# A change to a kernel

A Trainium2 kernel in raw Bass. Each change is traced through the code before it is run; then its result is given, and at the end why.

## The inputs

The reference program's inputs, by name, type and shape:

~~~text
x: float32 [32, 128, 128]
ctx_1024: float32 [32, 128, 128]
L0_xattn_Wq: float32 [128, 128]
L0_xattn_bq: float32 [128]
L0_xattn_Wk: float32 [128, 128]
L0_xattn_bk: float32 [128]
L0_xattn_Wv: float32 [128, 128]
L0_xattn_bv: float32 [128]
L0_xattn_Wo: float32 [128, 128]
L0_xattn_bo: float32 [128]
L0_ffn_conf_w: float32 [8, 128]
L0_ffn_conf_b: float32 [8]
L0_ffn_gate_w: float32 [8, 512, 128]
L0_ffn_up_w: float32 [8, 512, 128]
L0_ffn_down_w: float32 [8, 128, 512]
L0_ffn_wealth: float32 [8]
~~~

## The kernel

This version passes the check below. Parts that the changes do not touch are left out, as marked.

~~~python
from contextlib import ExitStack
import concourse.bass as bass
from concourse import mybir
ALU = mybir.AluOpType
ACT = mybir.ActivationFunctionType
AX_X = mybir.AxisListType.X
F32 = mybir.dt.float32
F16 = mybir.dt.float16
BF16 = mybir.dt.bfloat16
U32 = mybir.dt.uint32
# ... lines 11 to 17 stand in the diff
    E, _, I3 = w_pack.shape
    I = I3 // 3
    H, HD = 16, D // 16
    UB = 4
    UNITS = NB // UB
    UT = UB * L
# ... lines 24 to 30 stand in the diff
    NT = NB * L
    TB = 2
    TT = TB * P
    REGION = NT + TT
    ROW = D + 2
    TILES = (NT * TOP + E * (TT - 1)) // TT
# ... lines 37 to 39 left out
    with ExitStack() as ctx:
        def sb(name, shape, dt=F32):
            return ctx.enter_context(nc.sbuf_tensor(name, shape, dt))
        def sem(name):
            return ctx.enter_context(nc.semaphore(name))
        ident = sb("ident", [P, P])
# ... lines 46 to 52 stand in the diff
        eps = sb("eps", [P, UB])
        carrier = sb("carrier", [P, 5])
        iota8 = sb("iota8", [P, E])
        qk_s = sb("qk_s", [P, 2 * P + 2])
        Wk_s, Wq_s, bk_c, bq_c = qk_s[:, 0:P], qk_s[:, P:2 * P], qk_s[:, 2 * P:2 * P + 1], qk_s[:, 2 * P + 1:2 * P + 2]
        vo_s = sb("vo_s", [P, 4 * P + 3 * E])
        Wv_s, Wo_s, bv_b, bo_b = (vo_s[:, k * P:(k + 1) * P] for k in range(4))
        confT, cb_b, wealth_b = (vo_s[:, 4 * P + k * E:4 * P + (k + 1) * E] for k in range(3))
        bq_neg, bk_neg = sb("bq_neg", [P, 1]), sb("bk_neg", [P, 1])
        bq_one, bk_one = sb("bq_one", [P, 1]), sb("bk_one", [P, 1])
        x_all = sb("x_all", [P, NB, P])
        cT = [sb(f"cT{i}", [P, NCH, 2, CH]) for i in range(2)]
# ... lines 65 to 69 left out
        shift1 = sb("shift1", [P, UB])
        xhat = sb("xhat", [P, UB, P])
        xT = sb("xT", [P, UT])
# ... lines 73 to 88 stand in the diff
        ve2 = sb("ve2", [P, UB])
        nm2 = sb("nm2", [P, UB])
# ... lines 91 to 93 left out
        x2T = sb("x2T", [P, UT])
        conf = sb("conf", [P, UB, E])
        conf_e = sb("conf_e", [P, UB, E])
# ... lines 97 to 105 left out
        before = sb("before", [P, E], BF16)
        earlier = sb("earlier", [P, P], BF16)
# ... lines 108 to 140 left out
        xg_halves = xg[:].rearrange("p k s r -> p (k s r)").bitcast(F16).rearrange("p (k s r) -> p k s r", k=4, s=TB)
        xgT = sb("xgT", [P, 2, 2, TT], F16)
        y_to = sb("y_to", [P, 4, TB], U32)
        y_scale = sb("y_scale", [P, 4, TB])
        silu = sb("silu", [P, 2, HC * TT])
# ... lines 146 to 159 stand in the diff
        const_dve = sem("const_dve")
        x_loaded = [sem(f"x_loaded{i}") for i in range(2)]
# ... lines 162 to 164 left out
        mv1_done = sem("mv1_done")
        ve1_done = sem("ve1_done")
# ... lines 167 to 173 stand in the diff
        k_ps = sem("k_ps")
        v_ps = sem("v_ps")
# ... lines 176 to 194 stand in the diff
        ao_ps = sem("ao_ps")
        x1_done = sem("x1_done")
# ... lines 197 to 208 left out
        lg_ps = sem("lg_ps")
        lg_done = sem("lg_done")
        lg_exp = sem("lg_exp")
# ... lines 212 to 219 left out
        rows_to_done = sem("rows_to_done")
# ... lines 221 to 240 left out
        y_loaded = [sem(f"y_loaded{i}") for i in range(UNITS)]
        sum_done = sem("sum_done")
        out_done = sem("out_done")
        stored = sem("stored")
# ... lines 245 to 251 stand in the diff
                body(i * 2 + 1, 1)
                body(i * 2 + 2, 0)
            body(UNITS - 1, (UNITS - 1) % 2)
        def tiles(engine, step, ahead=0):
# ... lines 256 to 266 left out
        def first(u):
            return isinstance(u, int) and u == 0
        def last(u):
            return isinstance(u, int) and u == UNITS - 1
        @block.sync
        def _(sp):
# ... lines 273 to 297 left out
            for e in range(E):
                at = sp.value_load(pad_at[0:1, e:e + 1], min_val=e * REGION, max_val=e * REGION + NT)
# ... lines 300 to 302 left out
            def load_tile(i, k):
                at = sp.value_load(row_at[0:1, bass.ds(i, 1)], min_val=0, max_val=E * REGION)
# ... lines 305 to 315 left out
            for u in range(UNITS):
                sp.wait_ge(out_done, u + 1)
                sp.dma_start(out_tok[:, bass.ds(u * UB, UB), :], x_all[:, bass.ds(u * UB, UB), :]).then_inc(stored, 16)
            sp.wait_ge(stored, 16 * UNITS)
        @block.gpsimd
        def _(pool):
            n_made = [0]
            def made(ins):
                ins.then_inc(const_made, 1)
                n_made[0] += 1
                pool.wait_ge(const_made, n_made[0])
            def rstd(mv_done, mv, ve, nm, ve_done, rs, rs_done, shift, shift_done, u):
                pool.wait_ge(mv_done, UB * (u + 1))
                pool.tensor_tensor(nm[:], zero[:], mv[:, :, 0], ALU.subtract).then_inc(ve_done, 1)
                pool.tensor_tensor(ve[:], mv[:, :, 1], eps[:], ALU.add).then_inc(ve_done, 1)
                pool.wait_ge(ve_done, 2 * u + 2)
                pool.tensor_tensor(rs[:], ve[:], minus_half[:], ALU.pow).then_inc(rs_done, 1)
                pool.wait_ge(rs_done, u + 1)
# ... lines 334 to 350 stand in the diff
                pool.wait_ge(row_hi_done, u + 1)
                for s in range(TOP):
                    pool.tensor_tensor(row_halves[:, :, s, D:2 * D], x2hat[par][:], row_halves[:, :, s, 0:D], ALU.subtract).then_inc(row_lo_done, 1)
                if not first(u):
                    pool.wait_ge(id_next, u)
                pool.tensor_tensor(token_rows[:, :, :, D + 1], pair_id[:], unit_start[:], ALU.add).then_inc(row_id_done, 1)
            def dispatch(u, batches):
                if 0 in batches:
                    pool.wait_ge(row_lo_done, TOP * (u + 1))
                    pool.wait_ge(weights_done, TOP * (u + 1))
                    pool.wait_ge(rows_to_done, u + 1)
                    pool.wait_ge(row_id_done, u + 1)
                    pool.tensor_tensor(unit_start[:], unit_start[:], unit_ids[:], ALU.add).then_inc(id_next, 1)
                for b in batches:
                    for s in range(TOP):
                        pool.indirect_dma_start(by_expert, bass.IndirectOffsetOnAxis(ap=rows_to[:, s, b:b + 1], axis=0),
                                                token_rows[:, b, s, :], None).then_inc(dispatched, 16)
            def body(u, par):
                if not last(u):
                    front(u + 1)
                if not first(u):
# ... lines 372 to 384 stand in the diff
            made(pool.affine_select(ident[:], ones[:], [[1, P]], ALU.is_equal, 0.0, base=0, channel_multiplier=-1))
            made(pool.memset(minus_half[:], -0.5))
# ... lines 387 to 402 stand in the diff
            made(pool.affine_select(earlier[:], ones_b[:], [[1, P]], ALU.is_gt, 0.0, base=0, channel_multiplier=-1))
            made(pool.iota(region[:], [[REGION, E]], base=0, channel_multiplier=0, allow_small_or_imprecise_dtypes=True))
            made(pool.iota(pair_id[:], [[TOP * L, UB], [1, TOP]], base=0, channel_multiplier=TOP, allow_small_or_imprecise_dtypes=True))
            made(pool.iota(tile_no[:], [[1, SLOTS]], base=0, channel_multiplier=0, allow_small_or_imprecise_dtypes=True))
            made(pool.memset(before[:], 0.0))
            made(pool.memset(unit_ids[:], float(TOP * UT)))
# ... lines 409 to 418 stand in the diff
                body(i * 2, 0)
                body(i * 2 + 1, 1)
            body(UNITS - 2, 0)
            body(UNITS - 1, 1)
            dispatch(UNITS - 2, range(UB // 2))
# ... lines 424 to 427 left out
            def tile_step(i, k):
                if at_least(i, 1):
                    pool.wait_ge(y_done, TB * i)
                if before_end(i):
# ... lines 432 to 434 left out
                    pool.tensor_tensor(y_scale[:, k, :], xg[:, k, :, D], ones[:, 0:TB], ALU.mult).then_inc(y_to_done, 1)
# ... lines 436 to 444 left out
        def _(act):
            def weights(u, par, m):
                act.wait_ge(w_loaded[par], 16 * (u // 2) + 16)
                act.activation(w_hi[:, bass.ds(u * (3 * I) + m * I, I)], w_raw[par][:, m, :], ACT.Copy, scale=WSCALE).then_inc(whi_done, 1)
            def norm(dst, u, rs, shift, done):
                for b in range(UB):
                    act.activation(dst[:, b, :], x_all[:, bass.ds(u * UB + b, 1), :].rearrange("p o d -> p (o d)"),
                                   ACT.Identity, bias=shift[:, b:b + 1], scale=rs[:, b:b + 1]).then_inc(done, 1)
            def front_norm(u):
                act.wait_ge(shift1_done, u + 1)
                if not first(u):
                    act.wait_ge(xT_ps, u)
                norm(xhat, u, rstd1, shift1, xhat_done)
            def tail_norm(u, par):
                act.wait_ge(shift2_done, u + 1)
                norm(x2hat[par], u, rstd2, shift2, x2hat_done)
            def front_copy_x(u):
                act.wait_ge(xT_ps, u + 1)
                act.activation(xT[:], bank[0][:], ACT.Copy).then_inc(xT_copied, 1)
            def front_exp(u, m):
                ps, ready, bneg = ((bank[1], k_ps, bk_neg), (bank[0], q_ps, bq_neg))[m]
                act.wait_ge(ready, u + 1)
# ... lines 467 to 492 stand in the diff
            def tail_rows(u, par):
                act.wait_ge(x2hat_done, UB * (u + 1))
                if not first(u):
# ... lines 496 to 529 stand in the diff
                    tail_rows(u - 1, 1 - par)
            front_norm(0)
            front_copy_x(0)
# ... lines 533 to 544 stand in the diff
            tail_exp1(UNITS - 1)
            tail_rows(UNITS - 1, (UNITS - 1) % 2)
            tail_exp2(UNITS - 1)
            def results(i, kk):
# ... lines 549 to 552 left out
                for s in range(TB):
                    act.activation(y_sb[:, kk, s, :], bank[6 + kk % 2][:, s * P:(s + 1) * P], ACT.Copy,
                                   scale=y_scale[:, kk, s:s + 1]).then_inc(y_done, 1)
            def tile_step(i, k):
                if before_end(i):
                    for q in range(2):
# ... lines 559 to 561 left out
                        act.activation(silu[:, q, :], bank[q][:], ACT.Silu, scale=1.0 / WSCALE).then_inc(silu_done, 1)
# ... lines 563 to 575 left out
        def _(dve):
# ... lines 577 to 600 left out
            def elu_k(u, par):
                dve.wait_ge(exp_done, 2 * u + 1)
                dve.scalar_tensor_tensor(kT[:], bank[1][:], bk_one[:], expn[:, 0, :], ALU.add, ALU.max).then_inc(qk_done, 1)
# ... lines 604 to 632 stand in the diff
                for b in range(UB):
                    cols = slice(b * L, (b + 1) * L)
# ... lines 635 to 667 stand in the diff
                    ins.then_inc(router, 1)
                    step[0] = step[0] + 1
                    if wait:
                        dve.wait_ge(router, step[0])
                dve.wait_ge(lg_exp, u + 1)
# ... lines 673 to 679 left out
                dve.tensor_tensor(vdiff[:], top[:, :, 1], top[:, :, 0], ALU.subtract).then_inc(vdiff_done, 1)
                for b in range(UB):
                    done(dve.max_index(topi[:, b, :], top[:, b, :], bids[:, b, :]), wait=(b == UB - 1))
                for s in range(TOP):
                    done(dve.tensor_tensor(hot[:, s], iota8[:].unsqueeze(1).to_broadcast([P, UB, E]),
                                           topi[:, :, s:s + 1].to_broadcast([P, UB, E]), ALU.is_equal), wait=(s == 1))
                done(dve.tensor_tensor(chosen[:], hot[:, 0], hot[:, 1], ALU.add))
            def tail_weights(u):
# ... lines 688 to 697 left out
                dve.tensor_scalar(token_rows[:, :, 0, D], wts[:], 1.0 / WSCALE, None, ALU.mult).then_inc(weights_done, 1)
                dve.scalar_tensor_tensor(token_rows[:, :, 1, D], wts[:], 1.0 / WSCALE, vexp[:], ALU.mult, ALU.mult).then_inc(weights_done, 1)
            def tail_place(u):
                dve.wait_ge(rank_ps, u + 1)
                dve.tensor_tensor(rank[:], bank[7][:, 64:64 + UB * E].rearrange("p (b e) -> p b e", b=UB),
                                  region[:].unsqueeze(1).to_broadcast([P, UB, E]), ALU.add).then_inc(placing, 1)
                dve.tensor_reduce(chosen_sum[:], chosen[:].rearrange("p b e -> p e b"), AX_X, ALU.add).then_inc(placing, 1)
                dve.wait_ge(placing, 3 * u + 2)
                dve.tensor_tensor(place[:], hot[:], rank[:].unsqueeze(1).to_broadcast([P, TOP, UB, E]), ALU.mult).then_inc(placing, 1)
                dve.tensor_tensor(before[:], before[:], chosen_sum[:], ALU.add).then_inc(before_done, 1)
                dve.wait_ge(placing, 3 * u + 3)
                with nc.allow_low_precision(reason="a row's number is a whole number, exact in any of the types"):
                    dve.tensor_reduce(rows_to[:], place[:], AX_X, ALU.add).then_inc(rows_to_done, 1)
            def weights(u, par, m):
                dve.wait_ge(whi_done, 3 * u + m + 1)
                cols = bass.ds(u * (3 * I) + m * I, I)
                dve.scalar_tensor_tensor(w_lo[:, cols], w_raw[par][:, m, :], WSCALE, w_hi[:, cols], ALU.mult, ALU.subtract).then_inc(wlo_done, 1)
            def body(u, par):
                if not first(u):
# ... lines 717 to 758 stand in the diff
            for b_c, b_n, b_1 in ((bk_c, bk_neg, bk_one), (bq_c, bq_neg, bq_one)):
                dve.tensor_scalar(b_n[:], b_c, -1.0, None, ALU.mult).then_inc(const_dve, 1)
                dve.tensor_scalar(b_1[:], b_c, 1.0, None, ALU.add).then_inc(const_dve, 1)
            for i in range(2):
                dve.memset(Vexp[i][:], 0.0)
            dve.wait_ge(const_made, N_MADE)
            dve.tensor_reduce(headmask[:], headsel[:].rearrange("p r j -> p j r"), AX_X, ALU.add).then_inc(const_dve, 1)
# ... lines 766 to 782 stand in the diff
            n_table = [0]
            def entry(ins):
                ins.then_inc(table, 1)
# ... lines 786 to 789 left out
            dve.tensor_tensor(pad_at[:], count[:], region[0:1, :], ALU.add).then_inc(pad_at_done, 1)
# ... lines 791 to 836 left out
            for u in range(UNITS):
                dve.wait_ge(y_loaded[u], 16)
                xu = x_all[:, u * UB:(u + 1) * UB, :]
                dve.tensor_tensor(xu, xu, y_back[u % 2][:, u // 2, :, 0, :], ALU.add).then_inc(sum_done, 1)
                dve.wait_ge(sum_done, u + 1)
                dve.tensor_tensor(xu, xu, y_back[u % 2][:, u // 2, :, 1, :], ALU.add).then_inc(out_done, 1)
        @block.tensor
        def _(pe):
# ... lines 845 to 924 stand in the diff
                for b in range(UB):
                    ins = pe.transpose(bank[7][:, b * L:(b + 1) * L], x2hat[par][:, b, :], ident[:])
# ... lines 927 to 934 stand in the diff
                if not first(u):
                    pe.wait_ge(before_done, u)
                ps = bank[7][:, 64:64 + UB * E]
                pe.matmul(ps, earlier[:], chosen[:].rearrange("p b e -> p (b e)"), start=True, stop=False, skip_group_check=True)
                for b in range(UB - 1):
                    pe.matmul(ps[:, (b + 1) * E:].rearrange("p (n e) -> p n e", e=E), ones_b[:],
                              chosen[:, b:b + 1, :].to_broadcast([P, UB - 1 - b, E]), start=False, stop=False, skip_group_check=True)
                pe.matmul(ps.rearrange("p (b e) -> p b e", b=UB), ones_b[:], before[:].unsqueeze(1).to_broadcast([P, UB, E]),
                          start=False, stop=True, skip_group_check=True).then_inc(rank_ps, 1)
# ... lines 944 to 983 stand in the diff
            front_transpose_x(0)
# ... lines 985 to 995 stand in the diff
            tail_x2(UNITS - 1, (UNITS - 1) % 2)
            tail_logits(UNITS - 1)
            tail_rank(UNITS - 1)
            pe.wait_ge(before_done, UNITS)
            pe.matmul(bank[7][:, 96:96 + E], ones_b[:], before[:], start=True, stop=True).then_inc(count_ps, 1)
            def transposes(i, k):
# ... lines 1002 to 1004 left out
                for half in range(2):
                    for s in range(TB):
                        at = half * TB + s
                        ins = pe.transpose(bank[4 + k % 2][:, at * (P // 2):(at + 1) * (P // 2)].bitcast(F16),
                                           xg_halves[:, k % 4, s, half * P:(half + 1) * P], ident_h[:])
                ins.then_inc(xgT_ps, 1)
            def gate_up(i, k, col):
                pe.wait_ge(xgT_copied, i + 1)
                x_hi, x_lo = xgT[:, k % 2, 0, :], xgT[:, k % 2, 1, :]
                for q in range(2):
                    if at_least(i, 1):
                        pe.wait_ge(hid_done, 2 * i + q - 1)
                    for m, ready in ((0, gate_ps), (1, up_ps)):
                        for c in range(HC):
                            ps = bank[2 * m + q][:, c * TT:(c + 1) * TT]
# ... lines 1020 to 1022 left out
                            ins = pe.matmul(ps, w_lo[:, w], x_hi, start=False, stop=True, skip_group_check=True)
                        ins.then_inc(ready, 1)
            def down(i, k, col):
# ... lines 1026 to 1028 left out
                for c in range(IC):
                    w = bass.ds(col + (2 * I + c * P), P)
                    for s in range(TB):
                        ps = bank[6 + k % 2][:, s * P:(s + 1) * P]
# ... lines 1033 to 1035 left out
                        ins = pe.matmul(ps, hid_lo[:, k % 2, q, h], w_hi[:, w], start=False, stop=(c == IC - 1), skip_group_check=True)
# ... lines 1037 to 1066 left out
def kernel(**inputs):
# ... lines 1068 to 1073 left out
    half = length // 2
    def rows(name):
# ... lines 1076 to 1098 left out
~~~

## The check

Each version is built for the chip and then run in the instruction-level simulator with its race detector on. The run must end, and the outputs must be finite and agree with the reference within bounds. A version can fail by a data race, a semaphore race, a deadlock, NaN or inf, wrong values, a read of memory that it has not written, or a refusal by the build. The simulator fills memory that was never written with NaN and refuses most reads of bytes that still belong to an earlier tile.

## Change 1, to the kernel above

~~~diff
--- before.py
+++ after.py
@@ -11,7 +11,6 @@
 I32 = mybir.dt.int32
 P = 128
 WSCALE = 64.0
-KSCALE = 16.0
 EPS = 1e-5
 def attention_moe_kernel(nc, x_tok, ctx_dup, qk_pack, vo_pack, w_pack, out_tok):
     L, NB, D = x_tok.shape
@@ -24,7 +23,8 @@
     CH = 64
     NCH = UB * L // CH
     RG = 4
-    NBLK = 2 * RG
+    RJ = 2 * RG
+    SPAN = L + CH
     IC = I // P
     HC = IC // 2
     TOP = 2
@@ -46,7 +46,6 @@
         causal = sb("causal", [P, CH])
         headmask = sb("headmask", [P, 4])
         headsel = sb("headsel", [P, RG, 4])
-        blockdiag = sb("blockdiag", [P, P])
         ones = sb("ones", [P, P])
         minus_half = sb("minus_half", [P, UB])
         zero = sb("zero", [P, UB])
@@ -73,16 +72,10 @@
         expn = sb("expn", [P, 2, UT])
         qT = [sb(f"qT{i}", [P, UT]) for i in range(2)]
         kT = sb("kT", [P, UT])
-        q_hi, q_lo = ([sb(f"{n}{i}", [P, UT], F16) for i in range(2)] for n in ("q_hi", "q_lo"))
-        k_hi, k_lo = (sb(n, [P, UT], F16) for n in ("k_hi", "k_lo"))
-        k_scaled, q_scaled = (sb(n, [P, UT]) for n in ("k_scaled", "q_scaled"))
-        Khi, Klo = ([sb(f"{n}{i}", [P, NCH, 4, CH], F16) for i in range(2)] for n in ("Khi", "Klo"))
-        Vexp = [sb(f"Vexp{i}", [P, NCH, RG, 2, 32]) for i in range(2)]
-        Vtok = sb("Vtok", [CH, UB, P])
-        Ktok = sb("Ktok", [CH, UB, P])
-        state = [sb(f"state{i}", [P, UB, P]) for i in range(2)]
+        Kexp = [sb(f"Kexp{i}", [P, NCH, 4, CH]) for i in range(2)]
+        Vexp = [sb(f"Vexp{i}", [P, NCH, RJ, 32]) for i in range(2)]
         Z = sb("Z", [P, UT])
-        Pm = sb("Pm", [P, 4, UT])
+        Pm = sb("Pm", [P, 2, RJ, SPAN])
         oT = sb("oT", [P, UT])
         stats2 = sb("stats2", [P, UB, 6])
         mv2 = sb("mv2", [P, UB, 2])
@@ -146,14 +139,18 @@
         silu_warm = sb("silu_warm", [P, 1])
         hid = sb("hid", [P, 2, HC * TT])
         hid_hi = sb("hid_hi", [P, 2, 2, HC * TT], F16)
-        hid_lo = Klo[0][:].rearrange("p c j s -> p (c j s)").rearrange("p (k q t) -> p k q t", k=2, q=2)
+        hid_lo = Kexp[0][:].rearrange("p c j s -> p (c j s)").bitcast(F16)[:, 0:4 * HC * TT].rearrange("p (k q t) -> p k q t", k=2, q=2)
         y_sb = sb("y_sb", [P, 4, TB, P])
         BACK = UNITS // 2 * UB * TOP * P
         y_back = [w[:, 0:2 * BACK].bitcast(F32).rearrange("p (u b s d) -> p u b s d", u=UNITS // 2, b=UB, s=TOP)
                   for w in (w_hi, w_lo)]
         by_expert = nc.dram_tensor("by_expert", (E * REGION + TT, ROW), F32, kind="Internal").ap()
         by_token = nc.dram_tensor("by_token", (NT * TOP, D), F32, kind="Internal").ap()
-        bank = [ctx.enter_context(nc.psum_tensor(f"bank{i}", [P, 512], F32)) for i in range(8)]
+        low_banks = [ctx.enter_context(nc.psum_tensor(f"bank{i}", [P, 512], F32)) for i in range(2)]
+        scores4 = ctx.enter_context(nc.psum_tensor("scores4", [P, RG, 512], F32))
+        high_banks = [ctx.enter_context(nc.psum_tensor(f"bank{i}", [P, 512], F32)) for i in range(6, 8)]
+        bank = [b[:] for b in low_banks] + [scores4[:, r, :] for r in range(RG)] + [b[:] for b in high_banks]
+        score_groups = scores4[:, :, 0:2 * SPAN].rearrange("p r (j t) -> p r j t", j=2)
         qk_loaded = sem("qk_loaded")
         const_loaded = sem("const_loaded")
         const_made = sem("const_made")
@@ -167,7 +164,6 @@
         rstd1_done = sem("rstd1_done")
         shift1_done = sem("shift1_done")
         xhat_done = sem("xhat_done")
-        xb_done = sem("xb_done")
         xT_ps = sem("xT_ps")
         xT_copied = sem("xT_copied")
         q_ps = sem("q_ps")
@@ -176,19 +172,12 @@
         neg_done = sem("neg_done")
         exp_done = sem("exp_done")
         qk_done = sem("qk_done")
-        qkhi_done = sem("qkhi_done")
-        kmask_hi_done = sem("kmask_hi_done")
-        kmask_lo_done = sem("kmask_lo_done")
-        qkscaled_done = sem("qkscaled_done")
-        qklo_done = sem("qklo_done")
+        kexp_done = sem("kexp_done")
         vexp_done = sem("vexp_done")
-        ktok_ps = sem("ktok_ps")
-        ktok_copied = sem("ktok_copied")
-        state_ps = sem("state_ps")
-        state_done = sem("state_done")
         z_done = sem("z_done")
         scores_ps = sem("scores_ps")
-        p_done = sem("p_done")
+        diag_done = sem("diag_done")
+        off_done = sem("off_done")
         av_done = sem("av_done")
         o_done = sem("o_done")
         rz_done = sem("rz_done")
@@ -245,7 +234,7 @@
         block = ctx.enter_context(nc.Block())
         TABLE = 19
         ROWS_AT = 13
-        N_MADE = 24
+        N_MADE = 22
         def units(engine, body):
             body(0, 0)
             with engine.Fori(0, (UNITS - 2) // 2) as i:
@@ -334,17 +323,6 @@
                 pool.tensor_tensor(shift[:], nm[:], rs[:], ALU.mult).then_inc(shift_done, 1)
             def front(u):
                 rstd(mv1_done, mv1, ve1, nm1, ve1_done, rstd1, rstd1_done, shift1, shift1_done, u)
-            def front_low(u, par, m):
-                dst, src, hi = ((k_lo, k_scaled, k_hi), (q_lo[par], q_scaled, q_hi[par]))[m]
-                if m == 0 and not first(u):
-                    pool.wait_ge(kmask_lo_done, 4 * u)
-                pool.wait_ge(qkscaled_done, 2 * u + m + 1)
-                pool.wait_ge(qkhi_done, 2 * u + m + 1)
-                pool.tensor_tensor(dst[:], src[:], hi[:], ALU.subtract).then_inc(qklo_done, 1)
-            def front_bias(u):
-                pool.wait_ge(xhat_done, UB * (u + 1))
-                xu = x_all[:, bass.ds(u * UB, UB), :]
-                pool.tensor_tensor(xu, xu, bo_b.unsqueeze(1).to_broadcast([P, UB, P]), ALU.add).then_inc(xb_done, 1)
             def tail(u):
                 rstd(mv2_done, mv2, ve2, nm2, ve2_done, rstd2, rstd2_done, shift2, shift2_done, u)
             def tail_rows(u, par):
@@ -372,13 +350,8 @@
                     tail(u - 1)
                 if not (isinstance(u, int) and u < 2):
                     dispatch(u - 2, range(UB // 2))
-                if not last(u):
-                    front_low(u + 1, 1 - par, 0)
                 if not (isinstance(u, int) and u < 2):
                     dispatch(u - 2, range(UB // 2, UB))
-                if not last(u):
-                    front_low(u + 1, 1 - par, 1)
-                    front_bias(u + 1)
                 if not first(u):
                     tail_rows(u - 1, 1 - par)
             made(pool.memset(ones[:], 1.0))
@@ -387,16 +360,13 @@
             made(pool.memset(eps[:], EPS))
             made(pool.memset(zero[:], 0.0))
             front(0)
-            made(pool.memset(causal[:], 1.0 / (KSCALE * KSCALE)))
+            made(pool.memset(causal[:], 1.0))
             for half in range(2):
                 rows = slice(half * CH, half * CH + CH)
                 made(pool.affine_select(causal[rows, :], causal[rows, :], [[1, CH]], ALU.is_ge, 0.0, base=0, channel_multiplier=-1))
             ones_h = ones[:, 0:H].rearrange("p (r j) -> p r j", r=RG)
             made(pool.affine_select(headsel[:], ones_h, [[-4 * HD, RG], [-HD, 4]], ALU.is_ge, 0.0, base=0, channel_multiplier=1))
             made(pool.affine_select(headsel[:], headsel[:], [[4 * HD, RG], [HD, 4]], ALU.is_ge, 0.0, base=HD - 1, channel_multiplier=-1))
-            bd = blockdiag[:].rearrange("p (h k) -> p h k", h=H)
-            made(pool.affine_select(bd, ones[:].rearrange("p (h k) -> p h k", h=H), [[-HD, H], [0, HD]], ALU.is_ge, 0.0, base=0, channel_multiplier=1))
-            made(pool.affine_select(bd, bd, [[HD, H], [0, HD]], ALU.is_ge, 0.0, base=HD - 1, channel_multiplier=-1))
             made(pool.iota(iota8[:], [[1, E]], base=0, channel_multiplier=0, allow_small_or_imprecise_dtypes=True))
             made(pool.tensor_copy(ident_h[:], ident[:]))
             made(pool.memset(ones_b[:], 1.0))
@@ -409,10 +379,6 @@
             made(pool.memset(unit_start[:], 0.0))
             made(pool.memset(pad_row[:], 0.0))
             made(pool.memset(pad_row[:, D + 1:D + 2], FAR))
-            pool.wait_ge(const_loaded, 16)
-            front_bias(0)
-            front_low(0, 0, 0)
-            front_low(0, 0, 1)
             body(0, 0)
             body(1, 1)
             with pool.Fori(1, UNITS // 2 - 1) as i:
@@ -467,26 +433,19 @@
                 act.activation(expn[:, m, :], ps[:], ACT.Relu, bias=bneg[:], scale=-1.0).then_inc(neg_done, 1)
                 act.wait_ge(neg_done, 2 * u + m + 1)
                 act.activation(expn[:, m, :], expn[:, m, :], ACT.Exp, scale=-1.0).then_inc(exp_done, 1)
-            def front_high(u, par, m):
-                dst, src = ((k_hi, kT), (q_hi[par], qT[par]))[m]
-                act.wait_ge(qk_done, 2 * u + m + 1)
-                if m == 0 and not first(u):
-                    act.wait_ge(qklo_done, 2 * u - 1)
-                act.activation(dst[:], src[:], ACT.Copy, scale=KSCALE).then_inc(qkhi_done, 1)
-            def front_scale(u, par, m):
-                dst, src = ((k_scaled, kT), (q_scaled, qT[par]))[m]
-                act.wait_ge(qk_done, 2 * u + m + 1)
-                if not first(u):
-                    act.wait_ge(qklo_done, 2 * u + m - 1)
-                act.activation(dst[:], src[:], ACT.Copy, scale=KSCALE).then_inc(qkscaled_done, 1)
-            def front_keys_high(u, par):
-                act.wait_ge(qkhi_done, 2 * u + 1)
+            def front_keys(u, par):
+                act.wait_ge(qk_done, 2 * u + 1)
+                if not (isinstance(u, int) and u < 2):
+                    act.wait_ge(scores_ps, UB * (u - 1))
                 for j in range(4):
-                    act.activation(Khi[par][:, :, j, :], k_hi[:].rearrange("p (c s) -> p c s", s=CH), ACT.Copy,
-                                   scale=headmask[:, j:j + 1]).then_inc(kmask_hi_done, 1)
-            def front_ktok(u):
-                act.wait_ge(ktok_ps, u + 1)
-                act.activation(Ktok[:].rearrange("p b d -> p (b d)"), bank[0][0:CH, :], ACT.Copy).then_inc(ktok_copied, 1)
+                    act.activation(Kexp[par][:, :, j, :], kT[:].rearrange("p (c s) -> p c s", s=CH), ACT.Copy,
+                                   scale=headmask[:, j:j + 1]).then_inc(kexp_done, 1)
+            def off_scores(u, b):
+                act.wait_ge(scores_ps, UB * u + b + 1)
+                if b >= 2 or not first(u):
+                    act.wait_ge(av_done, UB * u + b - 1)
+                act.activation(Pm[:, b % 2, :, CH:L].rearrange("p (r j) t -> p r j t", r=RG),
+                               score_groups[:, :, :, CH:L], ACT.Copy).then_inc(off_done, 1)
             def tail_x2(u, par):
                 act.wait_ge(x2T_ps, u + 1)
                 act.activation(x2T[:], bank[7][:], ACT.Copy).then_inc(x2T_copied, 1)
@@ -496,34 +455,33 @@
                     act.wait_ge(dispatched, 16 * UB * TOP * u)
                 act.activation(row_halves[:, :, :, 0:D], x2hat[par][:].unsqueeze(2).to_broadcast([P, UB, TOP, D]), ACT.Copy).then_inc(row_hi_done, 1)
             def tail_exp1(u):
-                act.wait_ge(lg_done, u + 1)
-                act.activation(conf_e[:], conf[:], ACT.Exp, scale=-1.0).then_inc(lg_exp, 1)
+                act.wait_ge(lg_ps, u + 1)
+                act.activation(conf_e[:], bank[7][:, 0:UB * E].rearrange("p (b e) -> p b e", b=UB), ACT.Exp, scale=-1.0).then_inc(lg_exp, 1)
             def tail_exp2(u):
                 act.wait_ge(vdiff_done, u + 1)
                 act.activation(vexp[:], vdiff[:], ACT.Exp).then_inc(vexp_act, 1)
             def body(u, par):
+                off_scores(u, 0)
                 weights(u, par, 0)
+                if not last(u):
+                    front_norm(u + 1)
+                off_scores(u, 1)
+                if not last(u):
+                    front_exp(u + 1, 0)
+                    front_copy_x(u + 1)
+                if not first(u):
+                    tail_norm(u - 1, 1 - par)
+                off_scores(u, 2)
+                if not last(u):
+                    front_exp(u + 1, 1)
+                if not first(u):
+                    tail_x2(u - 1, 1 - par)
+                if not last(u):
+                    front_keys(u + 1, 1 - par)
+                off_scores(u, 3)
+                if not first(u):
+                    tail_exp1(u - 1)
                 weights(u, par, 1)
-                if not last(u):
-                    front_norm(u + 1)
-                    front_copy_x(u + 1)
-                if not first(u):
-                    tail_norm(u - 1, 1 - par)
-                if not last(u):
-                    front_exp(u + 1, 0)
-                    front_exp(u + 1, 1)
-                if not first(u):
-                    tail_x2(u - 1, 1 - par)
-                if not last(u):
-                    front_scale(u + 1, 1 - par, 0)
-                    front_high(u + 1, 1 - par, 0)
-                    front_scale(u + 1, 1 - par, 1)
-                    front_ktok(u + 1)
-                    front_high(u + 1, 1 - par, 1)
-                if not first(u):
-                    tail_exp1(u - 1)
-                if not last(u):
-                    front_keys_high(u + 1, 1 - par)
                 weights(u, par, 2)
                 if not first(u):
                     tail_exp2(u - 1)
@@ -533,12 +491,7 @@
             act.wait_ge(const_dve, 5)
             front_exp(0, 0)
             front_exp(0, 1)
-            front_high(0, 0, 0)
-            front_scale(0, 0, 0)
-            front_high(0, 0, 1)
-            front_scale(0, 0, 1)
-            front_keys_high(0, 0)
-            front_ktok(0)
+            front_keys(0, 0)
             units(act, body)
             tail_norm(UNITS - 1, (UNITS - 1) % 2)
             tail_x2(UNITS - 1, (UNITS - 1) % 2)
@@ -604,29 +557,16 @@
             def elu_q(u, par):
                 dve.wait_ge(exp_done, 2 * u + 2)
                 dve.scalar_tensor_tensor(qT[par][:], bank[0][:], bq_one[:], expn[:, 1, :], ALU.add, ALU.max).then_inc(qk_done, 1)
-            def front_keys_low(u, par):
-                dve.wait_ge(qklo_done, 2 * u + 1)
-                for j in range(4):
-                    dve.tensor_scalar(Klo[par][:, :, j, :], k_lo[:].rearrange("p (c s) -> p c s", s=CH),
-                                      headmask[:, j:j + 1], None, ALU.mult).then_inc(kmask_lo_done, 1)
             def front_v(u, par):
                 dve.wait_ge(v_ps, u + 1)
                 for half in range(2):
-                    ps = bank[2 + half]
                     for a in range(2):
                         rows = slice(a * CH, a * CH + CH)
                         cs = slice(half * NCH // 2, (half + 1) * NCH // 2)
-                        src = ps[rows, :].rearrange("p (x j a k) -> p x j a k", j=2, a=2, k=HD)[:, :, :, a, :]
-                        dst = Vexp[par][rows, cs].rearrange("p c r j (i a k) -> p (c r) j i a k", i=2, a=2)
-                        for j in range(2):
-                            bvv = bv_b[rows, :].rearrange("p (r j a k) -> p r j a k", r=RG, j=2, a=2)[:, :, j, a, :]
-                            dve.tensor_tensor(
-                                dst[:, :, j, j, a, :].rearrange("p (c r) k -> p c r k", r=RG),
-                                src[:, :, j, :].rearrange("p (c r) k -> p c r k", r=RG),
-                                bvv.unsqueeze(1).to_broadcast([CH, NCH // 2, RG, HD]), ALU.add).then_inc(vexp_done, 1)
-                    dve.tensor_tensor(Vtok[:, 2 * half:2 * half + 2, :],
-                                      ps[0:CH, :].rearrange("p (b c k) -> p b c k", b=2, c=2)[:, :, 0, :],
-                                      bv_b[0:CH, :].unsqueeze(1).to_broadcast([CH, 2, P]), ALU.add).then_inc(vexp_done, 1)
+                        src = bank[half][rows, :].rearrange("p (c g a k) -> p c g a k", g=RJ, a=2, k=HD)[:, :, :, a, :]
+                        dst = Vexp[par][rows, cs, :, a * HD:(a + 1) * HD]
+                        bvv = bv_b[rows, :].rearrange("p (g a k) -> p g a k", g=RJ, a=2)[:, :, a, :]
+                        dve.tensor_tensor(dst, src, bvv.unsqueeze(1).to_broadcast([CH, NCH // 2, RJ, HD]), ALU.add).then_inc(vexp_done, 1)
             def front_z(u, par):
                 if not first(u):
                     dve.wait_ge(o_done, u)
@@ -635,33 +575,23 @@
                     dve.tensor_tensor_scan(Z[:, cols], ones[:], qT[par][:, cols], 0.0, ALU.mult, ALU.add).then_inc(z_done, 1)
                 dve.wait_ge(z_done, UB * (u + 1))
                 dve.reciprocal(Z[:], Z[:]).then_inc(rz_done, 1)
-            def front_state(u, par):
-                dve.wait_ge(state_ps, u + 1)
-                dve.tensor_tensor(state[par][:], bank[1][:].rearrange("p (b k) -> p b k", b=UB),
-                                  blockdiag[:].unsqueeze(1).to_broadcast([P, UB, P]), ALU.mult).then_inc(state_done, 1)
-            def mask_scores(u, t):
-                dve.wait_ge(scores_ps, NBLK * u + t + 1)
-                if t >= 4:
-                    dve.wait_ge(av_done, NBLK * u + t - 3)
-                elif not first(u):
-                    dve.wait_ge(av_done, NBLK * u + t - 3)
-                dve.tensor_tensor(Pm[:, t % 4, :].rearrange("p (n t) -> p n t", t=CH),
-                                  bank[4 + t % 2][:].rearrange("p (n t) -> p n t", t=CH),
-                                  causal[:].unsqueeze(1).to_broadcast([P, UT // CH, CH]), ALU.mult).then_inc(p_done, 1)
+            def mask_scores(u, b):
+                dve.wait_ge(scores_ps, UB * u + b + 1)
+                if b >= 2 or not first(u):
+                    dve.wait_ge(av_done, UB * u + b - 1)
+                for at in (0, L):
+                    dve.tensor_tensor(Pm[:, b % 2, :, at:at + CH].rearrange("p (r j) t -> p r j t", r=RG),
+                                      score_groups[:, :, :, at:at + CH],
+                                      causal[:].unsqueeze(1).unsqueeze(1).to_broadcast([P, RG, 2, CH]), ALU.mult).then_inc(diag_done, 1)
             def tail_o(u, par):
-                dve.wait_ge(av_done, NBLK * (u + 1))
+                dve.wait_ge(av_done, UB * (u + 1))
                 dve.wait_ge(rz_done, u + 1)
                 dve.tensor_tensor(oT[:], bank[6][:], Z[:], ALU.mult).then_inc(o_done, 1)
             def tail_x1(u):
                 dve.wait_ge(ao_ps, u + 1)
-                dve.wait_ge(xb_done, u + 1)
                 xu = x_all[:, bass.ds(u * UB, UB), :]
                 dve.tensor_tensor(xu, bank[7][:].rearrange("p (b d) -> p b d", b=UB), xu, ALU.add).then_inc(x1_done, 1)
             ROUTER = 12
-            def tail_bids(u):
-                dve.wait_ge(lg_ps, u + 1)
-                lg = bank[7][:, 0:UB * E].rearrange("p (b e) -> p b e", b=UB)
-                dve.tensor_tensor(conf[:], lg, cb_b.unsqueeze(1).to_broadcast([P, UB, E]), ALU.add).then_inc(lg_done, 1)
             def tail_choose(u):
                 step = [ROUTER * u]
                 def done(ins, wait=True):
@@ -717,42 +647,30 @@
                     tail_o(u - 1, 1 - par)
                 if not last(u):
                     front_stats(u + 1, 1 - par)
-                mask_scores(u, 1)
-                if not last(u):
                     front_aggregate(u + 1)
-                weights(u, par, 0)
+                mask_scores(u, 0)
                 if not first(u):
                     tail_x1(u - 1)
                     tail_stats(u - 1)
-                weights(u, par, 1)
+                mask_scores(u, 1)
                 if not first(u):
                     tail_aggregate(u - 1)
+                front_z(u, par)
+                if not last(u):
+                    elu_k(u + 1, 1 - par)
                 mask_scores(u, 2)
-                front_z(u, par)
-                mask_scores(u, 3)
-                if not last(u):
-                    elu_k(u + 1, 1 - par)
-                mask_scores(u, 4)
+                weights(u, par, 0)
                 if not last(u):
                     elu_q(u + 1, 1 - par)
                     front_v(u + 1, 1 - par)
-                mask_scores(u, 5)
-                if not first(u):
-                    tail_bids(u - 1)
-                if not last(u):
-                    front_keys_low(u + 1, 1 - par)
                 if not first(u):
                     tail_choose(u - 1)
-                mask_scores(u, 6)
-                mask_scores(u, 7)
-                if not last(u):
-                    front_state(u + 1, 1 - par)
+                mask_scores(u, 3)
+                weights(u, par, 1)
                 weights(u, par, 2)
                 if not first(u):
                     tail_weights(u - 1)
                     tail_place(u - 1)
-                if not last(u):
-                    mask_scores(u + 1, 0)
             front_stats(0, 0)
             front_aggregate(0)
             dve.wait_ge(qk_loaded, 16)
@@ -766,17 +684,13 @@
             dve.wait_ge(const_dve, 5)
             elu_k(0, 0)
             elu_q(0, 0)
-            front_keys_low(0, 0)
             dve.wait_ge(const_loaded, 16)
             front_v(0, 0)
-            mask_scores(0, 0)
-            front_state(0, 0)
             units(dve, body)
             tail_o(UNITS - 1, (UNITS - 1) % 2)
             tail_x1(UNITS - 1)
             tail_stats(UNITS - 1)
             tail_aggregate(UNITS - 1)
-            tail_bids(UNITS - 1)
             tail_choose(UNITS - 1)
             tail_weights(UNITS - 1)
             tail_place(UNITS - 1)
@@ -845,80 +759,63 @@
             def front_transpose_x(u):
                 pe.wait_ge(xhat_done, UB * (u + 1))
                 if not first(u):
-                    pe.wait_ge(ktok_copied, u)
+                    pe.wait_ge(vexp_done, 4 * u - 2)
                 for b in range(UB):
                     ins = pe.transpose(bank[0][:, b * L:(b + 1) * L], xhat[:, b, :], ident[:])
                 ins.then_inc(xT_ps, 1)
             def front_project_k(u, par):
                 pe.wait_ge(ctx_loaded[par], 16 * (u // 2) + 16)
                 if not first(u):
-                    pe.wait_ge(state_done, u)
-                pe.matmul(bank[1][:], Wk_s, cT[par][:, :, 0, :], start=True, stop=True).then_inc(k_ps, 1)
+                    pe.wait_ge(vexp_done, 4 * u)
+                pe.matmul(bank[1], Wk_s, cT[par][:, :, 0, :], start=True, stop=True).then_inc(k_ps, 1)
             def front_project_q(u):
                 pe.wait_ge(xT_copied, u + 1)
-                pe.matmul(bank[0][:], Wq_s, xT[:], start=True, stop=True).then_inc(q_ps, 1)
+                pe.matmul(bank[0], Wq_s, xT[:], start=True, stop=True).then_inc(q_ps, 1)
             def front_values(u, par):
-                if not first(u):
-                    pe.wait_ge(vexp_done, 10 * u)
+                pe.wait_ge(qk_done, 2 * (u + 1))
                 for c in range(NCH):
-                    ins = pe.matmul(bank[2 + c // 4][:, (c % 4) * P:(c % 4 + 1) * P], cT[par][:, c, :, :], Wv_s, start=True, stop=True)
+                    ins = pe.matmul(bank[c // 4][:, (c % 4) * P:(c % 4 + 1) * P], cT[par][:, c, :, :], Wv_s, start=True, stop=True)
                 ins.then_inc(v_ps, 1)
-            def front_ktok(u):
-                pe.wait_ge(qk_done, 2 * u + 2)
-                for b in range(UB):
-                    ins = pe.transpose(bank[0][:, b * P:(b + 1) * P], kT[:, b * L:(b + 1) * L], ident[:])
-                ins.then_inc(ktok_ps, 1)
-            def front_state(u):
-                pe.wait_ge(ktok_copied, u + 1)
-                pe.wait_ge(vexp_done, 10 * (u + 1))
-                for b in range(UB):
-                    ins = pe.matmul(bank[1][:, b * P:(b + 1) * P], Ktok[:, b, :], Vtok[:, b, :], start=True, stop=True)
-                ins.then_inc(state_ps, 1)
-            def scores(u, par, t):
-                bb, r = t // RG, t % RG
-                rows = slice(32 * r, 32 * r + 32)
-                if t == 0:
-                    pe.wait_ge(kmask_hi_done, 4 * (u + 1))
-                    pe.wait_ge(kmask_lo_done, 4 * (u + 1))
-                    pe.wait_ge(qklo_done, 2 * (u + 1))
-                if t >= 2:
-                    pe.wait_ge(p_done, NBLK * u + t - 1)
-                elif not first(u):
-                    pe.wait_ge(p_done, NBLK * u + t - 1)
-                for n in range(4):
-                    c = bb * 4 + n
-                    q_h, q_l = q_hi[par][rows, c * CH:(c + 1) * CH], q_lo[par][rows, c * CH:(c + 1) * CH]
-                    for j in range(2):
-                        ps = bank[4 + t % 2][:, (n * 2 + j) * CH:(n * 2 + j + 1) * CH]
-                        k_h, k_l = Khi[par][rows, c, 2 * j:2 * j + 2, :], Klo[par][rows, c, 2 * j:2 * j + 2, :]
-                        pe.matmul(ps, k_h, q_h, start=(n == 0 and j == 0), stop=False, skip_group_check=True)
-                        pe.matmul(ps, k_h, q_l, start=False, stop=False, skip_group_check=True)
-                        ins = pe.matmul(ps, k_l, q_h, start=False, stop=True, skip_group_check=True)
+            def scores(u, par, b):
+                if b == 0:
+                    pe.wait_ge(kexp_done, 4 * (u + 1))
+                    pe.wait_ge(qk_done, 2 * (u + 1))
+                if b >= 1 or not first(u):
+                    pe.wait_ge(diag_done, 2 * (UB * u + b))
+                    pe.wait_ge(off_done, UB * u + b)
+                for j in range(2):
+                    for h in range(2):
+                        c = 2 * b + h
+                        at, n = (0, L) if h == 0 else (L, CH)
+                        for r in range(RG):
+                            rows = slice(32 * r, 32 * r + 32)
+                            ins = pe.matmul(scores4[:, r, j * SPAN + at:j * SPAN + at + n], Kexp[par][rows, c, 2 * j:2 * j + 2, :],
+                                            qT[par][rows, c * CH:c * CH + n], start=(j == 0 and h == 0), stop=True, skip_group_check=True)
                 ins.then_inc(scores_ps, 1)
-            def values(u, par, t):
-                bb, r = t // RG, t % RG
-                rows = slice(32 * r, 32 * r + 32)
-                if t == 0:
-                    pe.wait_ge(state_done, u + 1)
+            def values(u, par, b):
+                if b == 0:
+                    pe.wait_ge(vexp_done, 4 * (u + 1))
                     if not first(u):
                         pe.wait_ge(o_done, u)
-                    for b in range(UB):
-                        pe.matmul(bank[6][:, b * L + CH:(b + 1) * L], state[par][:, b, :], qT[par][:, b * L + CH:(b + 1) * L],
-                                  start=(b == 0), stop=False, skip_group_check=True)
-                pe.wait_ge(p_done, NBLK * u + t + 1)
-                for n in range(4):
-                    c = bb * 4 + n
+                pe.wait_ge(diag_done, 2 * (UB * u + b + 1))
+                pe.wait_ge(off_done, UB * u + b + 1)
+                for h in range(2):
+                    c = 2 * b + h
+                    at, n = (0, L) if h == 0 else (L, CH)
                     for j in range(2):
-                        ins = pe.matmul(bank[6][rows, c * CH:(c + 1) * CH], Vexp[par][:, c, r, j, :],
-                                        Pm[:, t % 4, (n * 2 + j) * CH:(n * 2 + j + 1) * CH],
-                                        start=False, stop=(j == 1), skip_group_check=True)
+                        for r in range(RG):
+                            ins = pe.matmul(bank[6][32 * r:32 * r + 32, c * CH:c * CH + n], Vexp[par][:, c, 2 * r:2 * r + 2, :].rearrange("p g k -> p (g k)")[:, 16 * j:16 * j + 32],
+                                            Pm[:, b % 2, 2 * r + j, at:at + n],
+                                            start=(b == 0 and h == 0 and j == 0), stop=(h == 1 and j == 1), skip_group_check=True)
                 ins.then_inc(av_done, 1)
             def tail_out(u):
+                if not first(u):
+                    pe.wait_ge(rows_to_done, u)
+                pe.matmul(bank[7].rearrange("p (b d) -> p b d", b=UB), ones[0:1, :], bo_b[0:1, :].unsqueeze(1).to_broadcast([1, UB, P]),
+                          start=True, stop=False, skip_group_check=True)
                 pe.wait_ge(o_done, u + 1)
-                if not first(u):
-                    pe.wait_ge(rows_to_done, u)
                 for b in range(UB):
-                    ins = pe.matmul(bank[7][:, b * P:(b + 1) * P], oT[:, b * L:(b + 1) * L], Wo_s, start=True, stop=True)
+                    ins = pe.matmul(bank[7][:, b * P:(b + 1) * P], oT[:, b * L:(b + 1) * L], Wo_s, start=False, stop=True, skip_group_check=True)
                 ins.then_inc(ao_ps, 1)
             def tail_x2(u, par):
                 pe.wait_ge(x2hat_done, UB * (u + 1))
@@ -927,8 +824,10 @@
                 ins.then_inc(x2T_ps, 1)
             def tail_logits(u):
                 pe.wait_ge(x2T_copied, u + 1)
+                pe.matmul(bank[7][:, 0:UB * E].rearrange("p (b e) -> p b e", b=UB), ones[0:1, :], cb_b[0:1, :].unsqueeze(1).to_broadcast([1, UB, E]),
+                          start=True, stop=False, skip_group_check=True)
                 for b in range(UB):
-                    ins = pe.matmul(bank[7][:, b * E:(b + 1) * E], x2T[:, b * L:(b + 1) * L], confT, start=True, stop=True)
+                    ins = pe.matmul(bank[7][:, b * E:(b + 1) * E], x2T[:, b * L:(b + 1) * L], confT, start=False, stop=True, skip_group_check=True)
                 ins.then_inc(lg_ps, 1)
             def tail_rank(u):
                 pe.wait_ge(router, 12 * u + 10)
@@ -944,40 +843,28 @@
             def body(u, par):
                 if not first(u):
                     tail_out(u - 1)
+                scores(u, par, 1)
+                values(u, par, 0)
+                if not last(u):
+                    front_project_k(u + 1, 1 - par)
+                    front_transpose_x(u + 1)
                 scores(u, par, 2)
-                values(u, par, 0)
-                if not last(u):
-                    front_transpose_x(u + 1)
+                if not last(u):
+                    front_project_q(u + 1)
+                values(u, par, 1)
+                if not first(u):
+                    tail_x2(u - 1, 1 - par)
+                if not last(u):
+                    front_values(u + 1, 1 - par)
                 scores(u, par, 3)
-                if not last(u):
-                    front_project_k(u + 1, 1 - par)
-                    front_project_q(u + 1)
-                scores(u, par, 4)
-                if not first(u):
-                    tail_x2(u - 1, 1 - par)
-                if not last(u):
-                    front_values(u + 1, 1 - par)
-                values(u, par, 1)
+                if not first(u):
+                    tail_logits(u - 1)
                 values(u, par, 2)
                 if not first(u):
-                    tail_logits(u - 1)
-                if not last(u):
-                    front_ktok(u + 1)
-                scores(u, par, 5)
+                    tail_rank(u - 1)
                 values(u, par, 3)
-                scores(u, par, 6)
-                values(u, par, 4)
-                scores(u, par, 7)
-                if not last(u):
-                    front_state(u + 1)
+                if not last(u):
                     scores(u + 1, 1 - par, 0)
-                if not first(u):
-                    tail_rank(u - 1)
-                values(u, par, 5)
-                if not last(u):
-                    scores(u + 1, 1 - par, 1)
-                values(u, par, 6)
-                values(u, par, 7)
             pe.wait_ge(qk_loaded, 16)
             front_project_k(0, 0)
             pe.wait_ge(const_made, 2)
@@ -985,11 +872,8 @@
             front_project_q(0)
             pe.wait_ge(const_loaded, 16)
             front_values(0, 0)
-            front_ktok(0)
             pe.wait_ge(const_made, N_MADE)
             scores(0, 0, 0)
-            scores(0, 0, 1)
-            front_state(0)
             pe.wait_ge(const_dve, 5)
             units(pe, body)
             tail_out(UNITS - 1)
~~~

### Trace

1. Hunks in order.
   - KSCALE is dropped. RJ=8 and SPAN=192 are added, blockdiag is dropped.
   - The fp16 hi/lo q and k, Vtok, Ktok and state are dropped. Kexp (fp32) and Vexp `[P,NCH,RJ,32]` come in, and Pm becomes `[P,2,8,192]`.
   - hid_lo aliases Kexp[0]. Banks 2-5 become `scores4`.
   - Semaphores: kexp_done, diag_done and off_done are added; xb_done, p_done, qklo_done, state_done and others go. N_MADE goes from 24 to 22.
   - Pool loses front_low, front_bias and the blockdiag selects.
   - ACT gains front_keys and off_scores, and tail_exp1 reads bank 7.
   - DVE gets new front_v and mask_scores and loses tail_bids and front_state.
   - PE gets new scores and values, and bias matmuls into bank 7. The ACT, DVE and PE bodies are reordered.

2. Space and counts.
   - Removed: 0.5 (blockdiag) + 6 (q/k halves) + 4 (scaled) + 16 (Khi, Klo) + 4 + 4 KiB. Added: 16 (Kexp) + 4 (Pm) KiB. SBUF use shrinks.
   - Two `made` calls leave, so 24-2=22 matches.
   - PSUM is 2+4+2 banks, and `scores4` starts on a bank boundary.
   - The old hid_lo filled Klo[0], 2048 fp16, so 4*HC*TT=2048. Kexp[0] has 8192 B, or 4096 fp16, and the slice fits.

3. Do the scores matmuls respect banks and bits?
   - For b, bank 2+r receives columns j*192+0..127 (h=0) and j*192+128..191 (h=1), the last ending at 384.
   - Each row tile r writes only its own bank, so different row tiles never share one.
   - `start=(j == 0 and h == 0)` clears bank r once. The other three writes find clear bits and overwrite, as the Trainium skill's PSUM page states for a matmul without first_mm. Columns are disjoint.

4. Is the causal product right?
   - h=0 multiplies keys of chunk 2b by 128 queries: t 0..63 is diagonal, 64..127 is fully visible. h=1 is diagonal at 128..191.
   - `for at in (0, L)` masks both diagonals, and off_scores copies CH:L unmasked. Pm is wholly written before values reads it.
   - KSCALE squared no longer appears in the scores, and causal is now 1.0. Scales agree.

5. Do the Vexp columns land on the right rows?
   - Group g has head data in columns 0..15 and memset zeros in 16..31.
   - For j=0, slice 0:32 is group 2r data then zeros. For j=1, slice 16:48 is zeros then group 2r+1 data. Rows 16j+8a+k of quadrant r are head 4r+2j+a, as required.
   - In bank 6 each quadrant gets its start at b=h=j=0. Columns 0..127 then accumulate over j, and 64..127 also over h. Later b find clear bits. Correct.

6. Counts for front_v: four increments a unit.
   - transpose_x(u) waits 4u-2, which is half 0 (bank 0) of unit u-1. project_k waits 4u, which covers bank 1.
   - front_values waits `qk_done` 2(u+1), after elu_k and elu_q have read banks 1 and 0. front_v's operands are three free dims, the same rank as those of the old Vexp writes.
   - The Vexp overwrite follows tail_o's `av_done` UB*u of the earlier unit.

7. Buffers of q and k.
   - Kexp[par] is rewritten after `scores_ps` UB*(u-1), which means all four blocks of u-2.
   - kT is rewritten by elu_k(u+1) after mask_scores(u,0), whose scores_ps implies kexp_done 4(u+1).
   - Pm slot b%2 waits `av_done` UB*u+b-1, i.e. block b-2. At u=1, b=0 it waits 3, which is block 2 of unit 0. Right.
   - front_z reads qT after scores_ps, which PE posts only after qk_done.

8. Removed waits. front_bias waited xhat_done and so also guarded rstd1 and shift1. Can Pool now overwrite them while ACT normalizes unit u? Pool front(u+1) waits mv1_done from front_aggregate(u+1). DVE issues that after elu_q(u), which waits on exp_done <- q_ps <- xT_copied <- xT_ps <- xhat_done 4(u+1). In the prologue elu_q(0) precedes body(0). The chain holds. tail_x1 on x_all has the same chain through ao_ps.

9. Bias matmuls.
   - `ones[0:1, :]` with bo_b row 0, start=True, spans bank 7. The Wo matmuls then add with start=False.
   - The earlier reader of bank 7 is covered by `rows_to_done`. Data are ready through const_loaded and N_MADE.
   - tail_logits does the same after x2T_copied. conf_e is rewritten after ACT's own earlier `vdiff_done` wait.
   - conf is no longer written in printed lines. Whether lines 673-679 read it is left out, and `conf_e` is the exponential the router waits for.
   - tail_rank writes bank 7 only after router, hence after lg_exp.

10. Deadlock, middle body u.
    - scores(u,0) was issued earlier. off(0) and mask(0) release scores(u,1) and values(u,0), then project_k and transpose_x. front_norm precedes off(1) on ACT and needs only front_aggregate, which precedes mask0.
    - ACT exp0 and copy_x release project_q. mask1, tail_aggregate and Pool tail release tail_norm, then off(2). av_done 4u+1 is posted by then.
    - exp1 releases elu_q, then front_values and front_v. tail_x2 gets its copy, and scores(u,3) needs mask2 and off(2).
    - logits, tail_exp1, tail_choose, tail_rank, mask3 and values(3) follow in order. No cycle. Bodies 0 and UNITS-1 only drop calls.

11. off_scores(u,b) and mask_scores(u,b) both wait `scores_ps` UB*u+b+1, and past the first two blocks of unit 0 also the same `av_done` count, then read disjoint columns of the same four banks. At blocks 0 to 2 no line orders them. The Trainium skill's PSUM page says two engines in one bank and quadrant collide, reads against reads included. On silicon this is a real hazard. No byte has an unordered write: PE rewrites only after diag_done 2(UB*u+b) and off_done UB*u+b. Whether the check counts two reads as a conflict is not shown. This stays open as the main risk.

12. Tile phase. Banks 2-5 are rewritten by PE after values(UNITS-1,3) waited both semaphores. hid_lo writes follow PE work that waited kexp_done. Closed.

13. Weighing. Shapes, counts, bits and waits agree. The riskiest new access is the paired ACT/DVE read of scores4. Against PE's rewrite it is closed by `pe.wait_ge(diag_done, 2 * (UB * u + b))` and the off_done wait; between the two readers nothing closes it at blocks 0 to 2. As neither read changes a byte, the simulated check is expected to pass, with a bank conflict (B) as the main alternative.

Verdict before the run: it passes the check (chance of passing: 62 in 100).

### Result

The version failed with a data race.

~~~text
PsumBankConflict: PSUM bank conflict (core 0): DVE READ(scores4) and the earlier Activation READ(scores4) both use PSUM bank 2, partitions 0-31, and nothing orders them: the earlier instruction is Activation instruction #14 and engine DVE is only synchronized with Activation instructions through #13.
Prior Instruction I-1079 : ACT Activation wait:S[scores_ps]>=1 out=[dt.float32@Pm_set+64:[[3072, 128], [192, 8], [1, 64]]] in=[dt.float32@scores4_set+64:[[2048, 128], [512, 4], [192, 2], [1, 64]], 0, 1, 0] func=ActivationFunctionType.Copy  update:S[off_done]++1
Current Instruction I-1774 : DVE TensorTensor wait:S[scores_ps]>=1 out=[dt.float32@Pm_set:[[3072, 128], [192, 8], [1, 64]]] in=[dt.float32@scores4_set:[[2048, 128], [512, 4], [192, 2], [1, 64]], dt.float32@causal_set:[[64, 128], [0, 4], [0, 2], [1, 64]]] op=AluOpType.mult  update:S[diag_done]++1
~~~

## Trying a fix

Step 11 found this: DVE's diagonal read and Activation #14's `off_scores` read of scores4 both wait only `scores_ps`>=1, so DVE, synchronized through #13, is unordered on bank 2. `mask_scores` must wait for `off_done`; the reverse wait would deadlock at block 3 through `lg_exp`.

~~~diff
--- before.py
+++ after.py
@@ -578,4 +578,5 @@
             def mask_scores(u, b):
                 dve.wait_ge(scores_ps, UB * u + b + 1)
+                dve.wait_ge(off_done, UB * u + b + 1)
                 if b >= 2 or not first(u):
                     dve.wait_ge(av_done, UB * u + b - 1)
~~~

Each block is now read by ACT, then DVE, and PE rewrites the banks only after both. No cycle appears: `off_scores(u, 3)` needs `elu_q(u + 1)` and block 2's mask, both before `mask_scores(u, 3)`, and `tail_exp1` follows it without needing that mask. The remaining risk is a fault hidden behind this early stop: a left-out read of `conf`, or the bias matmuls in bank 7. Passing is more likely than not. Chance of passing: 77 in 100.

The patched version passed the check.

The run confirms that the added `off_done` wait orders ACT's read before DVE's and that the build and check find no deadlock; the patched version was not run on a chip. It cures the fault and gives up the overlap of the two reads of one block. The older `scores_ps` wait in `mask_scores` is now implied by the new one. The run does not test the deadlock claimed for the reverse wait, though the printed order supports it.

## Why change 1 failed

The deciding rule is on the Trainium skill's PSUM page, and the check enforces it: two engines may not use one bank and quadrant at once, reads against reads included. Disjoint columns do not help. Before the change DVE was the one reader of the score banks, so no two readers could meet there, and DVE's wait on `scores_ps` and PE's wait on `p_done` kept PE and DVE apart. A chip would be at risk too: the page reports an error status and mostly wrong data for colliding readers.

The trace in hindsight. Step 11 found the exact pair and the rule, then left the matter open because "Whether the check counts two reads as a conflict is not shown". Step 13 assumed that "As neither read changes a byte, the simulated check is expected to pass". That treats the conflict as a matter of bytes, although the rule goes by bank and quadrant. The check's list does not name bank conflicts, but the result reports this one as a data race. The printed lines were enough: at the first block neither function issues its `av_done` wait, so nothing but the shared `scores_ps` count stood before either read. The space sum, the Vexp slices and the `av_done` counts in the other steps hold on recount. The trace named no second fault, and the patched version showed none.

To carry over. When a change lets two engines use the same PSUM bank, look for waits that order the two accesses, directly or through another engine, even if both only read. Compare their banks and quadrants, not their columns.
